# A change to a kernel

A Trainium2 kernel in Tile for eight cores. Each change is traced through the code before it is run; then its result is given, and at the end why.

## The inputs

From the reference program:

~~~python
kernel_name = 'mk_seq_preln_d1_jaxref_r8_f9361c'
~~~

The reference program's inputs, by name, type and shape, before any split over the cores:

~~~text
L0_attn_hidden_states: bfloat16 [4, 512, 512]
L0_attn_q_weight: bfloat16 [512, 512]
L0_attn_q_scale: bfloat16 [512]
L0_attn_k_weight: bfloat16 [128, 512]
L0_attn_k_scale: bfloat16 [128]
L0_attn_v_weight: bfloat16 [128, 512]
L0_attn_v_scale: bfloat16 [128]
L0_attn_o_weight: bfloat16 [512, 512]
L0_attn_o_scale: bfloat16 [512]
L0_ffn_w1: bfloat16 [1792, 512]
L0_ffn_mean_w1: bfloat16 [1792, 512]
L0_ffn_w2: bfloat16 [512, 1792]
L0_ffn_mean_w2: bfloat16 [512, 1792]
L0_ffn_w3: bfloat16 [1792, 512]
L0_ffn_mean_w3: bfloat16 [1792, 512]
~~~

## The kernel

This version passes the check below.

~~~python
from contextlib import ExitStack
import concourse.bass as bass
from concourse import masks, mybir
AX = ("core_a", "core_b", "hbm")
G8 = [list(range(8))]
F32 = mybir.dt.float32
BF = mybir.dt.bfloat16
F16 = mybir.dt.float16
ALU = mybir.AluOpType
ACT = mybir.ActivationFunctionType
X = mybir.AxisListType.X
HID = 512
INTER = 1792
SHI = INTER // 8
MSC = 256.0
TB = 2.0**50
TS = 2.0**50
def input_shard_spec():
    return {
        "L0_attn_hidden_states": (("core_a", "core_b"), None, None),
        "L0_attn_o_weight": (AX, None),
        "L0_attn_o_scale": (AX,),
        "L0_ffn_w1": (AX, None),
        "L0_ffn_mean_w1": (AX, None),
        "L0_ffn_w3": (AX, None),
        "L0_ffn_mean_w3": (AX, None),
        "L0_ffn_w2": (AX, None),
        "L0_ffn_mean_w2": (AX, None),
    }
def kernel(tc, ins, outs):
    nc = tc.nc
    out = outs[0]
    A = {k.replace("L0_attn_", "").replace("L0_ffn_", "f_"): v for k, v in ins.items()}
    ENG = mybir.EngineType
    with ExitStack() as es:
        const = es.enter_context(tc.sbuf_pool(name="const", bufs=1))
        wk2 = es.enter_context(tc.sbuf_pool(name="wk2", bufs=2))
        wkp = es.enter_context(tc.sbuf_pool(name="wkp", bufs=20))
        psx = es.enter_context(tc.psum_pool(name="psx", bufs=3))
        pmm = es.enter_context(tc.psum_pool(name="pmm", bufs=3))
        psm = es.enter_context(tc.psum_pool(name="psm", bufs=1))
        pss = es.enter_context(tc.psum_pool(name="pss", bufs=1))
        es.enter_context(tc.manual_schedule(engines={ENG.PE, ENG.Activation, ENG.DVE, ENG.Pool, ENG.SP}))
        x = A["hidden_states"]
        x_all = const.tile([128, 4, HID], BF, name="x_all")
        wn = const.tile([128, 6, HID], BF, name="wn")
        xv = x[0].rearrange("(t p) f -> p t f", p=128)
        qv = A["q_weight"][:, :].rearrange("(t p) f -> p t f", p=128)
        scb = const.tile([128, 8], BF, name="scb")
        nc.sync.dma_start(out=x_all[:, 0:2, :], in_=xv[:, 0:2, :])
        nc.scalar.dma_start(out=wn[:, 4, :], in_=A["k_weight"][:, :])
        nc.sync.dma_start(out=x_all[:, 2:4, :], in_=xv[:, 2:4, :])
        nc.sync.dma_start(out=wn[:, 0:2, :], in_=qv[:, 0:2, :])
        nc.scalar.dma_start(out=scb[:, 4:5], in_=A["k_scale"][:].rearrange("(p o) -> p o", o=1))
        nc.sync.dma_start(out=scb[:, 0:4], in_=A["q_scale"][:].rearrange("(t p) -> p t", p=128))
        nc.sync.dma_start(out=wn[:, 2:4, :], in_=qv[:, 2:4, :])
        fw = const.tile([112, 2, 2, HID], BF, name="fw")
        fm = const.tile([112, 2, 2, HID], BF, name="fm")
        for w, nm in ((0, "1"), (1, "3")):
            nc.sync.dma_start(out=fw[:, w, :, :], in_=A["f_w" + nm][:, :].rearrange("(c p) f -> p c f", p=112))
            nc.sync.dma_start(out=fm[:, w, :, :], in_=A["f_mean_w" + nm][:, :].rearrange("(c p) f -> p c f", p=112))
        fw2 = const.tile([128, 896], BF, name="fw2")
        fm2 = const.tile([128, 896], BF, name="fm2")
        nc.sync.dma_start(out=fw2[:], in_=A["f_w2"][:, :].rearrange("h (two f) -> (h two) f", two=2))
        nc.sync.dma_start(out=fm2[:], in_=A["f_mean_w2"][:, :].rearrange("h (two f) -> (h two) f", two=2))
        nc.sync.dma_start(out=wn[:, 5, :], in_=A["v_weight"][:, :])
        nc.sync.dma_start(out=scb[:, 5:6], in_=A["v_scale"][:].rearrange("(p o) -> p o", o=1))
        wo = const.tile([64, HID], BF, name="wo")
        nc.sync.dma_start(out=wo[:], in_=A["o_weight"][:, :])
        nc.sync.dma_start(out=scb[:64, 6:7], in_=A["o_scale"][:].rearrange("(p o) -> p o", o=1))
        wz = const.tile([128, 512], BF, name="wz")
        nc.vector.memset(wz[:].bitcast(F32), 0.0)
        half = const.tile([128, 1], F32, name="half")
        nc.vector.memset(half[:], -0.5)
        selq = const.tile([128, 2, 4, 4, 32], F16, name="selq")
        nc.vector.memset(selq[:].rearrange("p t r j s -> p (t r j s)").bitcast(F32), 0.0)
        selk = const.tile([128, 8, 32], F16, name="selk")
        nc.vector.memset(selk[:].rearrange("p g s -> p (g s)").bitcast(F32), 0.0)
        mpads = []
        for i in range(4):
            mp = const.tile([128, 4, 128], BF, name=f"mpad{i}")
            nc.vector.memset(mp[:].rearrange("p r s -> p (r s)").bitcast(F32), 0.0)
            mpads.append(mp)
        pid = nc.vector.partition_id()
        dume = const.tile([128, 1], F32, name="dume")
        nc.scalar.activation(out=dume[:], in_=half[:], func=ACT.Exp)
        id16 = const.tile([128, 128], F16, name="id16")
        masks.make_identity(nc, id16[:])
        WqT = const.tile([128, 2, 4, 4, 4, 32], F16, name="WqT")
        WkT = const.tile([128, 4, 8, 32], F16, name="WkT")
        nc.gpsimd.memset(WkT[:].rearrange("p k g s -> p (k g) s")[:, :, 16:32].bitcast(F32), 0.0)
        nc.gpsimd.memset(WqT[:].rearrange("p a k r j s -> p (a k r j) s")[:, :, 16:32].bitcast(F32), 0.0)
        idb = const.tile([128, 128], BF, name="idb")
        nc.vector.tensor_copy(out=idb[:], in_=id16[:])
        kb = const.tile([128, 1], F32, name="kb")
        idr = id16[:].rearrange("p (j s) -> p j s", s=32)
        nc.vector.tensor_reduce(out=kb[:], in_=idr[:, :, 16:17], axis=mybir.AxisListType.XY, op=ALU.add)
        nc.vector.tensor_scalar(out=kb[:], in0=kb[:], scalar1=MSC, scalar2=None, op0=ALU.mult)
        nc.vector.tensor_copy(out=selk[:, :, 0:16], in_=id16[:].rearrange("p (g s) -> p g s", s=16))
        for tp in range(2):
            for jl in range(2):
                nc.vector.tensor_copy(out=selq[:, tp, :, 2 * tp + jl, 0:16],
                                      in_=id16[:, jl * 64:(jl + 1) * 64].rearrange("p (r s) -> p r s", s=16))
        for i in range(6):
            wps = psx.tile([128, 512], F32, name="wps", tag="ex")
            nc.tensor.matmul(wps[:], lhsT=wz[:, 0:128], rhs=wz[:], start=True, stop=True)
        xnT = const.tile([128, 4, 512], F16, name="xnT")
        asum = const.tile([128, 8], F32, name="asum")
        cs = const.tile([128, 8], F32, name="cs")
        ch = const.tile([128, 8], F16, name="ch")
        WvT = const.tile([128, 4, 128], F16, name="WvT")
        def stats(xt, nm):
            st = wk2.tile([128, 6], F32, name="st" + nm)
            nc.vector.bn_stats(out=st[:], in_=xt)
            return st
        def rstd2(sts, nm):
            n = len(sts)
            mv = wk2.tile([128, n, 2], F32, name="mv" + nm)
            for i, st in enumerate(sts):
                nc.vector.bn_aggr(out=mv[:, i, :], in_=st[:])
            ve = wk2.tile([128, n], F32, name="ve" + nm)
            nc.vector.tensor_scalar(out=ve[:], in0=mv[:, :, 1], scalar1=1e-5, scalar2=None, op0=ALU.add)
            rs = wk2.tile([128, n], F32, name="rs" + nm)
            nc.gpsimd.tensor_tensor(out=rs[:], in0=ve[:], in1=half[:].to_broadcast([128, n]), op=ALU.pow)
            return mv, rs
        def wabs(t):
            src, n = (wn[:, t, :], 128) if t < 6 else (wo[:], 64)
            junk = wk2.tile([128, HID], BF, name="junk")
            nc.scalar.activation(out=junk[:n], in_=src, func=ACT.Abs, accum_out=asum[:n, t:t + 1])
        def wscale(lo, hi, n=128):
            nc.vector.scalar_tensor_tensor(out=cs[:n, lo:hi], in0=asum[:n, lo:hi], scalar=HID * 1e-8,
                                           in1=scb[:n, lo:hi], op0=ALU.max, op1=ALU.mult)
        idp = idb[:].rearrange("p (j r s) -> p r j s", j=2, r=4)
        def wtrans(t):
            if t == 4:
                tp = psx.tile([128, 4, 128], BF, name="wtp", tag="ex")
                for k in range(4):
                    nc.tensor.transpose(tp[:, k, :], wn[:, t, k * 128:(k + 1) * 128], idb[:])
                nc.scalar.activation(out=WkT[:].rearrange("p k g s -> p (k g) s")[:, :, 0:16],
                                     in_=tp[:].rearrange("p k (e s) -> p (k e) s", s=16), func=ACT.Sign)
            else:
                tp = psx.tile([128, 4, 4, 2, 16], F32, name="wtq", tag="ex")
                for k in range(4):
                    nc.tensor.matmul(tp[:, k], lhsT=wn[:, t, k * 128:(k + 1) * 128], rhs=idp, start=True, stop=True)
                j0 = 2 * (t % 2)
                nc.scalar.activation(out=WqT[:, t // 2].rearrange("p k r j s -> p (k r) j s")[:, :, j0:j0 + 2, 0:16],
                                     in_=tp[:].rearrange("p k r j s -> p (k r) j s"), func=ACT.Sign)
        sgs, Ds = {}, {}
        def wsat(t, dt):
            n = 128 if t < 6 else 64
            sg = const.tile([128, HID], dt, name=f"sg{t}")
            nc.gpsimd.tensor_scalar(out=sg[:n], in0=(wn[:, t, :] if t < 6 else wo[:]), scalar1=TS, scalar2=TS,
                                    op0=ALU.mult, op1=ALU.mult)
            sgs[t] = sg
        def wsg(t):
            n = 128 if t < 6 else 64
            nc.vector.tensor_scalar(out=sgs[t][:n], in0=sgs[t][:n], scalar1=1.0, scalar2=-1.0, op0=ALU.min, op1=ALU.max)
        def wD(t, dt):
            n = 128 if t < 6 else 64
            wscale(t, t + 1, n)
            D = const.tile([128, 128], dt, name=f"D{t}")
            idt = idb if dt == BF else id16
            nc.vector.tensor_scalar(out=D[:n, :n], in0=idt[:n, :n], scalar1=cs[:n, t:t + 1], scalar2=1.0 / HID,
                                    op0=ALU.mult, op1=ALU.mult)
            Ds[t] = D
        def wT(t, dst):
            n = 128 if t < 6 else 64
            tp = psm.tile([128, 4, n], F32, name=f"dtp{t}", tag="mx")
            for k in range(4):
                nc.tensor.matmul(tp[:, k, :], lhsT=sgs[t][:n, k * 128:(k + 1) * 128], rhs=Ds[t][:n, :n], start=True,
                                 stop=True)
            nc.scalar.copy(out=dst[:], in_=tp[:])
        cqk = const.tile([128, 2, 4], F32, name="cqk")
        ckp = const.tile([128, 2], F32, name="ckp")
        def kscale():
            wscale(4, 5)
            nc.vector.tensor_scalar(out=ch[:, 4:5], in0=cs[:, 4:5], scalar1=1.0 / HID, scalar2=None, op0=ALU.mult)
            ps = psm.tile([128, 2], F32, name="ckps", tag="mx")
            for a in range(2):
                nc.tensor.matmul(ps[:, a:a + 1], lhsT=selk[:, 4 * a:4 * a + 4, :].rearrange("p g s -> p (g s)"),
                                 rhs=ch[:, 4:5], start=True, stop=True)
            nc.vector.tensor_copy(out=ckp[:], in_=ps[:])
        def qsc_a(a):
            wscale(2 * a, 2 * a + 2)
            nc.vector.tensor_scalar(out=ch[:, 2 * a:2 * a + 2], in0=cs[:, 2 * a:2 * a + 2], scalar1=1.0 / HID, scalar2=None,
                                    op0=ALU.mult)
        def qsc_b(a):
            ps = psm.tile([128, 4], F32, name="cqps", tag="mx")
            for r in range(4):
                for tp in range(2):
                    nc.tensor.matmul(ps[:, r:r + 1], lhsT=selq[:, tp, r].rearrange("p j s -> p (j s)"),
                                     rhs=ch[:, 2 * a + tp:2 * a + tp + 1], start=tp == 0, stop=tp == 1)
            nc.vector.tensor_scalar(out=cqk[:, a, :], in0=ps[:], scalar1=0.25, scalar2=ckp[:, a:a + 1],
                                    op0=ALU.mult, op1=ALU.mult)
        def xnorm(t, mv, rs, i):
            xn = const.tile([128, HID], F16, name=f"xn{t}")
            nc.vector.tensor_scalar(out=xn[:], in0=x_all[:, t, :], scalar1=mv[:, i, 0:1], scalar2=rs[:, i:i + 1],
                                    op0=ALU.subtract, op1=ALU.mult)
            return xn
        def xtrans(t, xn):
            tp = pmm.tile([128, 4, 128], F16, name="tp", tag="mm")
            for k in range(4):
                nc.tensor.transpose(tp[:, k, :], xn[:, k * 128:(k + 1) * 128], id16[:])
            return tp
        def xevac(t, tp, act):
            dst = xnT[:, :, t * 128:(t + 1) * 128]
            if act:
                nc.scalar.copy(out=dst, in_=tp[:])
            else:
                nc.vector.tensor_copy(out=dst, in_=tp[:])
        KT = const.tile([128, 2, 512], F16, name="KT")
        KTm = const.tile([128, 2, 4, 512], F16, name="KTm")
        for a in range(2):
            nc.gpsimd.memset(KTm[:, a].rearrange("p j k -> p (j k)").bitcast(F32), 0.0)
        JO = (2, 3, 0, 1)
        def kproj(a, h, pool, tag):
            ps = pool.tile([128, 256], F32, name="kps", tag=tag)
            c = slice(h * 256, (h + 1) * 256)
            for k in range(4):
                nc.tensor.matmul(ps[:], lhsT=WkT[:, k, 4 * a:4 * a + 4, :].rearrange("p j s -> p (j s)"),
                                 rhs=xnT[:, k, c], start=k == 0, stop=k == 3)
            return ps
        KT = const.tile([128, 2, 512], F16, name="KT")
        def kevac(a, h, ps, act):
            o = KT[:, a, h * 256:(h + 1) * 256]
            if act:
                nc.scalar.activation(out=o, in_=ps[:], func=ACT.Identity, bias=kb[:])
            else:
                nc.vector.tensor_scalar(out=o, in0=ps[:], scalar1=kb[:], scalar2=None, op0=ALU.add)
        def kmask(a):
            for j in JO:
                g = slice(32 * j, 32 * j + 32)
                nc.gpsimd.tensor_copy(out=KTm[g, a, j, :], in_=KT[g, a, :])
        QT = const.tile([128, 2, 4, 256], F16, name="QT")
        xo = const.tile([128, 4, 256], F16, name="xo")
        def qproj(a, r, pool, tag):
            ps = pool.tile([128, 256], F32, name="qps", tag=tag)
            for k in range(4):
                nc.tensor.matmul(ps[:], lhsT=WqT[:, a, k, r].rearrange("p j s -> p (j s)"), rhs=xo[:, k, :],
                                 start=k == 0, stop=k == 3)
            nc.scalar.activation(out=QT[:, a, r, :], in_=ps[:], func=ACT.Copy, scale=cqk[:, a, r:r + 1])
        V = const.tile([128, 4, 8, 17], BF, name="V")
        vps = {}
        def vproj(pool, tag, ts):
            if ts[0] == 0:
                vpt = pool.tile([128, 4, 128], F32, name="vps", tag=tag)
                vps[0] = vpt
            ps = vps[0]
            for t in ts:
                for k in range(4):
                    nc.tensor.matmul(ps[:, t, :], lhsT=xnT[:, k, t * 128:(t + 1) * 128], rhs=WvT[:, k, :],
                                     start=k == 0, stop=k == 3)
            if ts[-1] == 3:
                nc.scalar.copy(out=V[:, :, :, 0:16], in_=ps[:].rearrange("p t (g d) -> p t g d", d=16))
        def warm(n):
            for i in range(n):
                wps = psm.tile([128, 512], F32, name="wps2", tag="mx")
                nc.tensor.matmul(wps[:], lhsT=wz[:, 0:128], rhs=wz[:], start=True, stop=True)
        wabs(4)
        wtrans(4)
        warm(2)
        s0 = stats(x_all[:, 0, :], "a")
        s1 = stats(x_all[:, 1, :], "b")
        mv0, rs0 = rstd2([s0, s1], "a")
        s2 = stats(x_all[:, 2, :], "c")
        s3 = stats(x_all[:, 3, :], "d")
        mv1, rs1 = rstd2([s2, s3], "b")
        wtrans(0)
        warm(2)
        wabs(0)
        wabs(1)
        kscale()
        xn0 = xnorm(0, mv0, rs0, 0)
        xn1 = xnorm(1, mv0, rs0, 1)
        tp0 = xtrans(0, xn0)
        tp1 = xtrans(1, xn1)
        xevac(0, tp0, True)
        xevac(1, tp1, True)
        xn2 = xnorm(2, mv1, rs1, 0)
        xn3 = xnorm(3, mv1, rs1, 1)
        wtrans(1)
        tp2 = xtrans(2, xn2)
        tp3 = xtrans(3, xn3)
        xevac(2, tp2, False)
        xevac(3, tp3, False)
        k0 = kproj(0, 0, psm, "mx")
        nc.vector.tensor_copy(out=xo[:], in_=xnT[:, :, bass.ds((pid % 2) * 256, 256)])
        qsc_a(0)
        k1 = kproj(0, 1, psx, "ex")
        kevac(0, 0, k0, True)
        kevac(0, 1, k1, False)
        qsc_b(0)
        wabs(5)
        qproj(0, 0, pmm, "mm")
        W13 = const.tile([128, 8, INTER], BF, name="W13")
        W2 = const.tile([128, 8, 14, 64], BF, name="W2")
        Wo = const.tile([128, 8, 4, 64], BF, name="Wo")
        sW13 = const.tile([128, 8, SHI], BF, name="sW13")
        sW2 = const.tile([128, 14, 64], BF, name="sW2")
        sWo = const.tile([128, 4, 64], BF, name="sWo")
        every = const.tile([128, 8, 8], F32, name="every")
        d = const.tile([112, 2, 2, HID], BF, name="d")
        d2 = const.tile([128, 896], BF, name="d2")
        co = const.tile([128, 4], F32, name="co")
        sd = const.tile([112, 2, 2, HID], BF, name="sd")
        sd2 = const.tile([128, 896], BF, name="sd2")
        nco = const.tile([128, 4], F32, name="nco")
        flat = lambda ap: ap.rearrange("p c f -> p (c f)")
        ones = const.tile([128, 128], F32, name="ones")
        nc.gpsimd.memset(ones[:], 1.0)
        part = const.tile([128, 8], F32, name="part")
        nc.gpsimd.memset(part[:], 0.0)
        nc.gpsimd.memset(V[:, :, :, 16:17], 1.0)
        def fp_d(w):
            a, b, o, t = (fw[:, w], fm[:, w], d[:, w], sd[:, w]) if w < 2 else (fw2[:], fm2[:], d2[:], sd2[:])
            nc.gpsimd.tensor_tensor(out=o, in0=a, in1=b, op=ALU.subtract)
            nc.gpsimd.tensor_scalar(out=t, in0=o, scalar1=TB, scalar2=TB, op0=ALU.mult, op1=ALU.mult)
        fp_d(0)
        kmask(0)
        wsat(5, BF)
        wsat(6, BF)
        fp_d(1)
        fp_d(2)
        pidg = nc.gpsimd.partition_id()
        x_own = const.tile([128, 2, HID], BF, name="x_own")
        def xown():
            nc.gpsimd.tensor_copy(out=x_own[:], in_=x_all[:, bass.ds((pidg % 2) * 2, 2), :])
        def fp_abs(w, h):
            n, m = (112, 512) if w < 2 else (128, 448)
            src = (flat(d[:, w]) if w < 2 else d2[:])[:, h * m:(h + 1) * m]
            jf = wk2.tile([128, 512], BF, name="junkf")
            nc.scalar.activation(out=jf[:n, :m], in_=src, func=ACT.Abs, accum_out=part[:n, 4 * h + w:4 * h + w + 1])
        def fp_x():
            with tc.collective(replica_groups=G8, shared_outs=[every[:]], sems=1) as cc:
                (s0,) = cc.sems
                inc = cc.remote_dma_broadcast_einops(every[:], part[:], remote_sem=s0, repeat="R p f -> S p R f")
                cc.wait_inc(s0, inc, acquire=[every[:]])
        tot = const.tile([128, 4], F32, name="tot")
        def fp_tot():
            nc.vector.tensor_reduce(out=tot[:], in_=every[:].rearrange("p r (h f) -> p f r h", h=2), axis=mybir.AxisListType.XY, op=ALU.add)
        def fp_coef():
            cps = psm.tile([128, 4], F32, name="cps", tag="mx")
            nc.tensor.matmul(cps[:], lhsT=ones[:], rhs=tot[:], start=True, stop=True)
            nc.vector.tensor_scalar(out=co[:], in0=cps[:], scalar1=1.0 / (HID * INTER), scalar2=None, op0=ALU.mult)
            nc.vector.tensor_scalar(out=nco[:], in0=co[:], scalar1=-1.0, scalar2=None, op0=ALU.mult)
        def fp_mix(w):
            n = 112 if w < 2 else 128
            t, b = (flat(sd[:, w]), flat(fm[:, w])) if w < 2 else (sd2[:], fm2[:])
            nc.vector.tensor_scalar(out=t, in0=t, scalar1=co[:n, w:w + 1], scalar2=nco[:n, w:w + 1], op0=ALU.min,
                                    op1=ALU.max)
            nc.gpsimd.tensor_tensor(out=t, in0=t, in1=b, op=ALU.add)
        def fp_w(w, b):
            tp = psm.tile([128, 2, SHI], BF, name="ftp", tag="mx")
            for kl in range(2):
                k = 2 * b + kl
                for c in range(2):
                    nc.tensor.transpose(tp[:, kl, c * 112:(c + 1) * 112], sd[:, w, c, k * 128:(k + 1) * 128],
                                        idb[:112, :112])
            nc.scalar.copy(out=sW13[:, w * 4 + 2 * b:w * 4 + 2 * b + 2, :], in_=tp[:])
        def fp_w2(lo, hi):
            tp = psm.tile([128, hi - lo, 128], BF, name="ftp2", tag="mx")
            for c in range(lo, hi):
                nc.tensor.transpose(tp[:, c - lo, :], sd2[:, c * 128:(c + 1) * 128], idb[:])
            nc.scalar.activation(out=sW2[:].rearrange("p (two c) h -> p two c h", two=2)[:, :, lo:hi, :],
                                 in_=tp[:].rearrange("p c (h two) -> p two c h", two=2), func=ACT.Copy, scale=0.5)
        def fp_gather():
            with tc.collective(replica_groups=G8, shared_outs=[W13[:], W2[:], Wo[:]], sems=3) as cc:
                s0, s1, s2 = cc.sems
                i2 = cc.remote_dma_broadcast_einops(Wo[:].rearrange("p r k h -> p r (k h)"),
                                                    sWo[:].rearrange("p k h -> p (k h)"), remote_sem=s2,
                                                    repeat="R p f -> S p R f")
                i0 = cc.remote_dma_broadcast_einops(W13[:], sW13[:], remote_sem=s0, repeat="R p k i -> S p k (R i)")
                i1 = cc.remote_dma_broadcast_einops(W2[:].rearrange("p r t h -> p r (t h)"),
                                                    sW2[:].rearrange("p t h -> p (t h)"), remote_sem=s1,
                                                    repeat="R p f -> S p R f")
                cc.wait_inc(s2, i2, acquire=[Wo[:]])
                cc.wait_inc(s0, i0, acquire=[W13[:]])
                cc.wait_inc(s1, i1, acquire=[W2[:]])
        shr = pss.tile([128, 512], F32, name="shr")
        Q2 = {}
        units = [(0, 0), (0, 1), (1, 0), (1, 1)]
        MROW = (0, 1, 2, 3)
        MHALF = ()
        EFULL = ()
        def M(step, jl):
            qt, a = units[step // 8]
            i = step % 4
            r = (step % 8) // 4 * 2 + i // 2
            jp = 1 - i % 2
            mp = mpads[qt * 2 + a]
            j = jp + 2 * jl
            ps = pmm.tile([128, 512], F32, name="mps", tag="mm")
            if step in MROW:
                g = slice(32 * j, 32 * j + 16)
            elif step in MHALF:
                g = slice(64 * jl, 64 * jl + 64)
            else:
                g = slice(0, 128)
            rhs = KT[g, a, :] if step in MROW else KTm[g, a, j, :]
            nc.tensor.matmul(ps[:], lhsT=QT[g, a, r, qt * 128:(qt + 1) * 128], rhs=rhs, start=True, stop=True)
            nc.vector.tensor_reduce(out=mp[:, r, 32 * j + 16:32 * j + 17], in_=ps[:], axis=X, op=ALU.max, negate=True)
        def T(hu):
            qt, a = units[hu // 2]
            rh = hu % 2
            mp = mpads[qt * 2 + a]
            mst = shr[:, 256:384].bitcast(BF).rearrange("p (r q) -> p r q", r=2)
            for rl in range(2):
                nc.tensor.transpose(mst[:, rl, :], mp[:, 2 * rh + rl, :], idb[:])
            q2 = wk2.tile([128, 2, 128], F16, name="q2")
            nc.vector.scalar_tensor_tensor(out=q2[:], in0=mst, scalar=1.0 / MSC,
                                           in1=QT[:, a, 2 * rh:2 * rh + 2, qt * 128:(qt + 1) * 128], op0=ALU.mult,
                                           op1=ALU.add)
            Q2[hu] = q2
        attn, PT, PVt = {}, {}, {}
        SP = {}
        def E_mm(e, jl, ktls):
            hu = e // 4
            a = units[hu // 2][1]
            j = e % 2 + 2 * jl
            if ktls[0] == 0:
                sps = psx.tile([128, 2, 256], F32, name="sps", tag="ex")
                SP[e, jl] = sps
            for ktl in ktls:
                kt = e % 4 // 2 * 2 + ktl
                g = slice(0, 128) if e in EFULL else slice(64 * jl, 64 * jl + 64)
                nc.tensor.matmul(SP[e, jl][:, ktl, :], lhsT=KTm[g, a, j, kt * 128:(kt + 1) * 128], rhs=Q2[hu][g],
                                 start=True, stop=True)
        def E_act(e, jl):
            p = wkp.tile([128, 2, 2, 128], BF, name="p")
            nc.scalar.activation(out=p[:].rearrange("p k r q -> p k (r q)"), in_=SP[e, jl][:], func=ACT.Exp)
            PT[e // 4, e % 2 + 2 * jl, e % 4 // 2] = p
        def ME(st):
            e = st - LAG
            m, x = st < 32, 0 <= e < 32
            pair = st in MHALF or st in MROW
            if m:
                M(st, 0)
            if m and pair:
                M(st, 1)
            if x and e in EFULL:
                E_mm(e, 0, (0, 1))
                E_act(e, 0)
            elif x:
                for ktl in range(2):
                    for jl in range(2):
                        E_mm(e, jl, (ktl,))
                for jl in range(2):
                    E_act(e, jl)
            if m and not pair:
                M(st, 1)
            if x and e in EFULL:
                E_mm(e, 1, (0, 1))
                E_act(e, 1)
        def PV(hu, j):
            a = units[hu // 2][1]
            pv = PVt[hu] = shr[:, 0:136].rearrange("p (m d) -> p m d", d=17)
            for rl in range(2):
                for kt in range(4):
                    nc.tensor.matmul(pv[:, j * 2 + rl, :], lhsT=PT[hu, j, kt // 2][:, kt % 2, rl, :],
                                     rhs=V[:, kt, 4 * a + j, :], start=kt == 0, stop=kt == 3)
        def norm(hu):
            qt, a = units[hu // 2]
            rh = hu % 2
            if qt not in attn:
                atn = wk2.tile([128, HID], BF, name="attn")
                attn[qt] = atn
            at, pv = attn[qt], PVt[hu]
            rec = wk2.tile([128, 8, 1], F32, name="rec")
            nc.vector.reciprocal(out=rec[:], in_=pv[:, :, 16:17])
            ov = at[:, a * 256:a * 256 + 256].rearrange("p (j r d) -> p j r d", r=4, d=16)[:, :, 2 * rh:2 * rh + 2, :]
            nc.vector.tensor_tensor(out=ov, in0=pv[:, :, 0:16].rearrange("p (j r) d -> p j r d", r=2),
                                    in1=rec[:].rearrange("p (j r) o -> p j r o", r=2).to_broadcast([128, 4, 2, 16]),
                                    op=ALU.mult)
        X1, HT, GG, AT, YP = {}, {}, {}, {}, {}
        def tail_a(qt, ks):
            at = attn[qt]
            if ks[0] == 0:
                atn = wk2.tile([128, 4, 128], BF, name="atT")
                AT[qt] = atn
            tp = (pmm if qt else psm).tile([128, len(ks), 128], BF, name="ttp", tag="mm" if qt else "mx")
            for i, k in enumerate(ks):
                nc.tensor.transpose(tp[:, i, :], at[:, k * 128:(k + 1) * 128], idb[:])
            nc.scalar.copy(out=AT[qt][:, ks[0]:ks[-1] + 1, :], in_=tp[:])
        def tail_y(qt, ks):
            if ks[0] == 0:
                ypt = psm.tile([128, 8, 64], F32, name="yp", tag="mx")
                YP[qt] = ypt
                nc.tensor.matmul(ypt[:].rearrange("p r h -> p (r h)"), lhsT=idb[:], rhs=x_own[:, qt, :], start=True,
                                 stop=False)
            for k in ks:
                nc.tensor.matmul(YP[qt][:], lhsT=AT[qt][:, k, :], rhs=Wo[:, :, k, :], start=False, stop=k == 3)
        def tail_b(qt):
            yp = YP[qt][:].rearrange("p r h -> p (r h)")
            mv, rs = rstd2([stats(yp, "c")], "c")
            x1 = wk2.tile([128, HID], F32, name="x1")
            nc.scalar.copy(out=x1[:], in_=yp)
            X1[qt] = x1
            return mv, rs
        HH = {}
        def tail_h(qt, mv, rs):
            h = wk2.tile([128, HID], BF, name="h")
            nc.vector.tensor_scalar(out=h[:], in0=X1[qt][:], scalar1=mv[:, 0, 0:1], scalar2=rs[:, 0:1],
                                    op0=ALU.subtract, op1=ALU.mult)
            HH[qt] = h
        def tail_c(qt):
            h = HH[qt]
            tp = psm.tile([128, 4, 128], BF, name="ttp", tag="mx")
            for k in range(4):
                nc.tensor.transpose(tp[:, k, :], h[:, k * 128:(k + 1) * 128], idb[:])
            hT = wk2.tile([128, 4, 128], BF, name="hT")
            nc.scalar.copy(out=hT[:], in_=tp[:])
            HT[qt] = hT
            G = wk2.tile([128, 14, 128], BF, name="G")
            GG[qt] = G
        def ffn(qt, m):
            hT, G = HT[qt], GG[qt]
            ps = pmm.tile([128, 2, 2, 128], F32, name="gu", tag="mm")
            for w in range(2):
                for ml in range(2):
                    it = 2 * m + ml
                    for k in range(4):
                        nc.tensor.matmul(ps[:, w, ml, :], lhsT=W13[:, w * 4 + k, it * 128:(it + 1) * 128],
                                         rhs=hT[:, k, :], start=k == 0, stop=k == 3)
            th = wk2.tile([128, 2, 128], BF, name="th")
            nc.scalar.activation(out=th[:], in_=ps[:, 0], func=ACT.Tanh, scale=0.5)
            sg = wk2.tile([128, 2, 128], F32, name="sgt")
            nc.vector.scalar_tensor_tensor(out=sg[:], in0=th[:], scalar=1.0, in1=ps[:, 0], op0=ALU.add, op1=ALU.mult)
            nc.vector.tensor_tensor(out=G[:, 2 * m:2 * m + 2, :], in0=sg[:], in1=ps[:, 1], op=ALU.mult)
        FO = {}
        def fin_mm(its):
            if its[0] == 0:
                fon = shr[:].rearrange("p (r h) -> p r h", r=8)
                FO[0] = fon
            for it in its:
                nc.tensor.matmul(FO[0], lhsT=GG[0][:, it, :], rhs=W2[:, :, it, :], start=it == 0, stop=it == 13)
        of = out[:, :, :].rearrange("b (hf qt q) f -> qt q (b hf) f", hf=2, qt=2)
        def send(qt, o, c0, n):
            oal = const.tile([128, 8, n], BF, name=f"oall{qt}_{c0}")
            with tc.collective(replica_groups=G8, shared_outs=[oal[:]], sems=1) as cc:
                (s0,) = cc.sems
                inc = cc.remote_dma_broadcast_einops(oal[:], o[:], remote_sem=s0, repeat="R p f -> S p R f")
                cc.wait_inc(s0, inc, acquire=[oal[:]])
            nc.sync.dma_start(out=of[qt, :, :, c0:c0 + n], in_=oal[:])
        def fin_out():
            o = const.tile([128, HID], BF, name="o0")
            nc.vector.tensor_tensor(out=o[:], in0=FO[0].rearrange("p r h -> p (r h)"), in1=X1[0][:], op=ALU.add)
            send(0, o, 0, HID)
        def fin_parts(parts):
            os_, oals, c0 = [], [], 0
            for n in parts:
                os_.append((c0, const.tile([128, n], BF, name=f"oh{c0}")))
                oals.append(const.tile([128, 8, n], BF, name=f"oall1_{c0}"))
                c0 += n
            with tc.collective(replica_groups=G8, shared_outs=[oal[:] for oal in oals], sems=len(parts)) as cc:
                incs = []
                for (c0, o), oal, sem, n in zip(os_, oals, cc.sems, parts):
                    fo = pmm.tile([128, n // 64, 64], F32, name="foh", tag="mm")
                    for it in range(14):
                        nc.tensor.matmul(fo[:], lhsT=GG[1][:, it, :], rhs=W2[:, c0 // 64:(c0 + n) // 64, it, :],
                                         start=it == 0, stop=it == 13)
                    nc.vector.tensor_tensor(out=o[:], in0=fo[:].rearrange("p r h -> p (r h)"),
                                            in1=X1[1][:, c0:c0 + n], op=ALU.add)
                    incs.append(cc.remote_dma_broadcast_einops(oal[:], o[:], remote_sem=sem, repeat="R p f -> S p R f"))
                for (c0, o), oal, sem, n, inc in zip(os_, oals, cc.sems, parts, incs):
                    cc.wait_inc(sem, inc, acquire=[oal[:]])
                    nc.sync.dma_start(out=of[1, :, :, c0:c0 + n], in_=oal[:])
        rest, mr = {}, {}
        LAG = 6
        F = {}
        def at_step(st, *fs):
            F.setdefault(st, []).extend(fs)
        def stash(dct, key, fn):
            dct[key] = fn()
        def k1p(h, pool, tag):
            kevac(1, h, kproj(1, h, pool, tag), True)
        at_step(0, lambda: qproj(0, 1, psm, "mx"), lambda: wtrans(2), lambda: wabs(2))
        at_step(1, lambda: qproj(0, 2, psx, "ex"), lambda: fp_abs(0, 0))
        at_step(2, lambda: wtrans(3), lambda: k1p(0, psm, "mx"), lambda: wabs(3), lambda: wsg(5))
        at_step(3, lambda: qproj(0, 3, psm, "mx"), lambda: qsc_a(1), lambda: fp_abs(0, 1), lambda: wD(5, BF))
        at_step(4, lambda: k1p(1, psx, "ex"), lambda: qsc_b(1), lambda: kmask(1), lambda: fp_abs(1, 0))
        at_step(5, lambda: qproj(1, 0, psm, "mx"), lambda: fp_abs(1, 1))
        at_step(6, lambda: wT(5, WvT))
        at_step(7, lambda: qproj(1, 1, psm, "mx"), lambda: fp_abs(2, 0))
        at_step(8, lambda: vproj(psm, "mx", (0, 1)))
        at_step(9, lambda: vproj(psm, "mx", (2, 3)), lambda: fp_abs(2, 1), fp_x, xown)
        at_step(10, lambda: qproj(1, 2, psm, "mx"))
        at_step(11, lambda: wabs(6), lambda: wsg(6))
        at_step(12, lambda: qproj(1, 3, psm, "mx"), fp_tot)
        at_step(13, fp_coef)
        at_step(14, lambda: fp_mix(0), lambda: wD(6, BF))
        at_step(15, lambda: fp_mix(1), lambda: wT(6, sWo))
        at_step(16, lambda: fp_mix(2), lambda: fp_w(0, 0))
        at_step(17, lambda: fp_w(0, 1))
        at_step(18, lambda: fp_w(1, 0))
        at_step(19, lambda: fp_w(1, 1))
        at_step(20, lambda: fp_w2(0, 4))
        at_step(21, lambda: fp_w2(4, 7), fp_gather)
        for hu in range(7):
            o = 4 * hu + LAG
            at_step(o + 4, lambda hu=hu: PV(hu, 0), lambda hu=hu: PV(hu, 1))
            at_step(o + 5, lambda hu=hu: PV(hu, 2), lambda hu=hu: PV(hu, 3))
            at_step(o + 6, lambda hu=hu: norm(hu))
        at_step(23, lambda: tail_a(0, (0, 1)))
        at_step(25, lambda: tail_a(0, (2, 3)))
        at_step(26, lambda: tail_y(0, (0, 1, 2, 3)), lambda: stash(mr, 0, lambda: tail_b(0)))
        at_step(27, lambda: tail_h(0, *mr[0]))
        at_step(28, lambda: tail_c(0))
        at_step(29, lambda: ffn(0, 0))
        at_step(31, lambda: ffn(0, 1))
        at_step(33, lambda: ffn(0, 2))
        at_step(34, lambda: ffn(0, 3))
        at_step(35, lambda: ffn(0, 4))
        at_step(36, lambda: tail_a(1, (0, 1)))
        at_step(37, lambda: tail_y(1, (0, 1)), lambda: PV(7, 0), lambda: PV(7, 2), lambda: PV(7, 1), lambda: PV(7, 3),
                lambda: norm(7),  lambda: ffn(0, 5), lambda: tail_a(1, (2, 3)),  lambda: ffn(0, 6), lambda: tail_y(1, (2, 3)),
                lambda: stash(mr, 1, lambda: tail_b(1)),  lambda: fin_mm(range(0, 10)),
                lambda: tail_h(1, *mr[1]), lambda: tail_c(1), lambda: fin_mm(range(10, 14)), lambda: fin_out())
        for m in range(7):
            at_step(46, lambda m=m: ffn(1, m))
        at_step(47, lambda: fin_parts((256, 256)))
        for st in range(48):
            ME(st)
            if st % 4 == 0 and 4 <= st <= 32:
                T(st // 4 - 1)
            for f in F.get(st, []):
                f()
~~~

## The check

Each version is built for the chip and then run in the instruction-level simulator with its race detector on. The run must end, and the outputs must be finite and agree with the reference within bounds. A version can fail by a data race, a semaphore race, a deadlock, NaN or inf, wrong values, a read of memory that it has not written, or a refusal by the build. The simulator fills memory that was never written with NaN and refuses most reads of bytes that still belong to an earlier tile. Tile gives a tile its slot at its first write; tiles of one tag take their slots in the order in which the code first writes them, while other ready work may be reordered; a deadlock over slots is found when the kernel is built.

## Change 1, to the kernel above

~~~diff
--- before.py
+++ after.py
@@ -380,8 +380,6 @@
         Q2 = {}
         units = [(0, 0), (0, 1), (1, 0), (1, 1)]
         MROW = (0, 1, 2, 3)
-        MHALF = ()
-        EFULL = ()
         def M(step, jl):
             qt, a = units[step // 8]
             i = step % 4
@@ -392,8 +390,6 @@
             ps = pmm.tile([128, 512], F32, name="mps", tag="mm")
             if step in MROW:
                 g = slice(32 * j, 32 * j + 16)
-            elif step in MHALF:
-                g = slice(64 * jl, 64 * jl + 64)
             else:
                 g = slice(0, 128)
             rhs = KT[g, a, :] if step in MROW else KTm[g, a, j, :]
@@ -422,35 +418,30 @@
                 SP[e, jl] = sps
             for ktl in ktls:
                 kt = e % 4 // 2 * 2 + ktl
-                g = slice(0, 128) if e in EFULL else slice(64 * jl, 64 * jl + 64)
+                g = slice(64 * jl, 64 * jl + 64)
                 nc.tensor.matmul(SP[e, jl][:, ktl, :], lhsT=KTm[g, a, j, kt * 128:(kt + 1) * 128], rhs=Q2[hu][g],
                                  start=True, stop=True)
         def E_act(e, jl):
             p = wkp.tile([128, 2, 2, 128], BF, name="p")
             nc.scalar.activation(out=p[:].rearrange("p k r q -> p k (r q)"), in_=SP[e, jl][:], func=ACT.Exp)
             PT[e // 4, e % 2 + 2 * jl, e % 4 // 2] = p
-        def ME(st):
-            e = st - LAG
-            m, x = st < 32, 0 <= e < 32
-            pair = st in MHALF or st in MROW
-            if m:
-                M(st, 0)
-            if m and pair:
+        def E(e):
+            for ktl in range(2):
+                for jl in range(2):
+                    E_mm(e, jl, (ktl,))
+            for jl in range(2):
+                E_act(e, jl)
+        def ME(st, es, mid):
+            pair = st in MROW
+            M(st, 0)
+            if pair:
                 M(st, 1)
-            if x and e in EFULL:
-                E_mm(e, 0, (0, 1))
-                E_act(e, 0)
-            elif x:
-                for ktl in range(2):
-                    for jl in range(2):
-                        E_mm(e, jl, (ktl,))
-                for jl in range(2):
-                    E_act(e, jl)
-            if m and not pair:
+            for e in es:
+                E(e)
+            for f in mid:
+                f()
+            if not pair:
                 M(st, 1)
-            if x and e in EFULL:
-                E_mm(e, 1, (0, 1))
-                E_act(e, 1)
         def PV(hu, j):
             a = units[hu // 2][1]
             pv = PVt[hu] = shr[:, 0:136].rearrange("p (m d) -> p m d", d=17)
@@ -595,32 +586,61 @@
         at_step(19, lambda: fp_w(1, 1))
         at_step(20, lambda: fp_w2(0, 4))
         at_step(21, lambda: fp_w2(4, 7), fp_gather)
-        for hu in range(7):
+        for hu in range(6):
             o = 4 * hu + LAG
             at_step(o + 4, lambda hu=hu: PV(hu, 0), lambda hu=hu: PV(hu, 1))
             at_step(o + 5, lambda hu=hu: PV(hu, 2), lambda hu=hu: PV(hu, 3))
             at_step(o + 6, lambda hu=hu: norm(hu))
         at_step(23, lambda: tail_a(0, (0, 1)))
         at_step(25, lambda: tail_a(0, (2, 3)))
-        at_step(26, lambda: tail_y(0, (0, 1, 2, 3)), lambda: stash(mr, 0, lambda: tail_b(0)))
+        at_step(26, lambda: tail_y(0, (2, 3)), lambda: stash(mr, 0, lambda: tail_b(0)))
         at_step(27, lambda: tail_h(0, *mr[0]))
         at_step(28, lambda: tail_c(0))
         at_step(29, lambda: ffn(0, 0))
-        at_step(31, lambda: ffn(0, 1))
-        at_step(33, lambda: ffn(0, 2))
-        at_step(34, lambda: ffn(0, 3))
-        at_step(35, lambda: ffn(0, 4))
-        at_step(36, lambda: tail_a(1, (0, 1)))
-        at_step(37, lambda: tail_y(1, (0, 1)), lambda: PV(7, 0), lambda: PV(7, 2), lambda: PV(7, 1), lambda: PV(7, 3),
-                lambda: norm(7),  lambda: ffn(0, 5), lambda: tail_a(1, (2, 3)),  lambda: ffn(0, 6), lambda: tail_y(1, (2, 3)),
-                lambda: stash(mr, 1, lambda: tail_b(1)),  lambda: fin_mm(range(0, 10)),
-                lambda: tail_h(1, *mr[1]), lambda: tail_c(1), lambda: fin_mm(range(10, 14)), lambda: fin_out())
-        for m in range(7):
-            at_step(46, lambda m=m: ffn(1, m))
-        at_step(47, lambda: fin_parts((256, 256)))
-        for st in range(48):
-            ME(st)
-            if st % 4 == 0 and 4 <= st <= 32:
+        ESCHED = {e + LAG: [e] for e in range(24)}
+        ESCHED.update({28: [22, 23], 29: [24], 30: [25, 26], 31: [27]})
+        MID = {}
+        MID[26] = [lambda: tail_y(0, (0, 1))]
+        for st in range(32):
+            ME(st, ESCHED.get(st, []), MID.get(st, []))
+            if st % 4 == 0 and st:
                 T(st // 4 - 1)
             for f in F.get(st, []):
                 f()
+        norm(5)
+        ffn(0, 1)
+        T(7)
+        PV(6, 0)
+        PV(6, 2)
+        ffn(0, 2)
+        E(28)
+        PV(6, 1)
+        PV(6, 3)
+        E(29)
+        norm(6)
+        ffn(0, 3)
+        E(30)
+        ffn(0, 4)
+        E(31)
+        tail_a(1, (0, 1))
+        PV(7, 0)
+        PV(7, 2)
+        tail_y(1, (0, 1))
+        ffn(0, 5)
+        PV(7, 1)
+        PV(7, 3)
+        norm(7)
+        ffn(0, 6)
+        tail_a(1, (2, 3))
+        fin_mm(range(0, 2))
+        tail_y(1, (2, 3))
+        mr[1] = tail_b(1)
+        fin_mm(range(2, 10))
+        tail_h(1, *mr[1])
+        fin_mm(range(10, 12))
+        tail_c(1)
+        fin_mm(range(12, 14))
+        fin_out()
+        for m in range(7):
+            ffn(1, m)
+        fin_parts((256, 256))
~~~

### Trace

1. The diff, hunk by hunk.
 - `MHALF`, `EFULL` and their branches go: the slice `g` in `M` and `E_mm`.
 - `E(e)` is new and `ME` takes `(st, es, mid)`: tag `ex` (psx, 3 slots), tag `mm` (pmm, 3 slots), `p` (wkp, 20 slots).
 - The PV loop shrinks from 7 to 6 values of `hu`; bank `shr`.
 - `tail_y(0, ...)` splits over `MID[26]` and `F[26]`; the one `mx` slot of psm.
 - `ESCHED` gives E's steps; the main loop ends at 32.
 - The steps from 32 on become straight-line code: `norm(5)`, `T(7)`, `PV(6..7)`, `E(28..31)`, `ffn`, `tail_*`, `fin_*`.

2. Do the removed branches change any operand? Both tuples were empty, so `M` took `slice(0, 128)` outside `MROW`, and `E_mm` took `slice(64 * jl, 64 * jl + 64)`. The same slices remain. For steps 0 to 3, `pair` is still true and both M calls come first. The old `else` order M0, E, M1 is kept, with `mid` placed before M1. No operand differs.

3. Is every e issued exactly once? `{e + LAG: [e] for e in range(24)}` gives steps 6..29. The update overwrites 28 with [22, 23] and 29 with [24], and adds 30: [25, 26] and 31: [27]. Entry 29 had held 23, which moves to 28. So the loop covers 0..27, and `E(28)`..`E(31)` follow by hand. All 32 appear once.

4. Is `Q2[hu]` present before each E? `T(st // 4 - 1)` runs after `ME(st)`, at 4, 8, ..., 28, giving T(0)..T(6). First trip: E(0) at step 6, with T(0) at 4. Middle: E(20) at 26, with T(5) at 24; the advanced E(23) at 28 also uses T(5). Last in the loop: E(24) at 29, with T(6) at 28. E(28) needs `Q2[7]`, and `T(7)` stands before it. T(7) reads `mp` rows 2 and 3 of unit 3, made by M steps 28..31, all issued. The dictionary reads are all met.

5. Slots of `q2` (2): T(6) takes the slot of Q2[4], whose last reader E(19) is at step 25. T(7) takes that of Q2[5], whose last reader E(23) is at step 28. Both readers precede on PE, so no instruction waits on a later one.

6. Does `PV` ever read a missing `PT`? `E_act` stores key `(e // 4, e % 2 + 2 * jl, e % 4 // 2)`, so j = 0 and 2 need the even e of a unit, and j = 1 and 3 the odd ones. PV(5, 0) and PV(5, 1) at step 30 need e = 20..23, issued by 28. PV(6,0) and PV(6,2) need 24 and 26, from steps 29 and 30. PV(6,1) and PV(6,3) need 25 and 27, from 30 and 31. PV(7,0) and PV(7,2) come after E(28) and E(30); PV(7,1) and PV(7,3) after E(29) and E(31). Every key exists.

7. Slots of `p`: each E writes two tiles. Before step 28, PV(4, ·) at 26 and 27 has read all of hu 4. Live counts: hu 5 complete, 8; after E(24), 10; after E(25) and E(26), 14; PV(5,0/1) leaves 10; E(27) makes 12; PV(5,2/3) leaves 8. The peak is 14 of 20. Under strict rotation, the tile numbered 63 takes the place of 43, which belongs to hu 5 and has been read. There is room either way.

8. Can two E calls in one step jam `ex`? E(22) fills two of three slots. E(23) takes the third, and its second tile waits for an exp of E(22), already earlier on ScalarE. That exp writes a free `p` slot and needs nothing later from PE. No cycle.

9. The split `tail_y(0)`. `AT[0]` is filled by tail_a at 23 and 25; norm(3), which feeds chunks 2 and 3, is at 24. At 26, the mid call allocates `ypt` after the step 25 copy has released `mx`, and issues the identity matmul with `start=True` and k = 0, 1. Then M(26,1) writes another pool, and `F[26]` runs PV(4,0) and PV(4,1) in `shr`, then k = 2, 3, then `tail_b(0)`. Could another group clear the partial sum's bits? The Trainium skill's PSUM page states that a first matmul clears bits over one 2 KiB bank in the quadrants written. `ypt` is 8 × 64 × 4 = 2048 bytes, a bank of its own, and no `mx` tile is first written between the halves. The sum survives.

10. Does reading `Wo` before M(26,1) close a ring with the gather? `fp_gather` is issued at step 21 from `sWo`, `sW13` and `sW2`, all produced at or before 21. `cc.wait_inc(s2, i2, acquire=[Wo[:]])` precedes the read. The sends need nothing from step 26 on any core, so PE can only wait a while.

11. The `norm` calls. The loop puts norm(5) at 26 + 6 = 32, which never runs from `F`; the explicit `norm(5)` replaces it. It precedes PV(6,0), which overwrites `shr` columns 0:136. `norm(6)` follows all four PV(6) calls and precedes PV(7,0). `norm(7)` follows all of PV(7). No other `F` key is 32 or above, so nothing else is lost.

12. `shr` is shared by `pv` (0:136), `mst` (256:384) and `FO` (0:512). T(7) writes `mst` before PV(6); each PV group runs its four kt without interruption, so clears from later groups touch only finished sums. Is q2's VectorE read against PV's PE write unordered? Both use the one tile `shr`, and Tile serializes a same-bank pair of engines within a tensor. `fin_mm(range(0, 2))` starts after norm(7), and nothing else writes `shr` before it = 13, though its accumulation is now cut into four pieces. Only it == 0 carries start.

13. Tail tags. `tail_y(1, (0, 1))` holds `mx`; ffn and `tail_a(1, ...)` use `mm`, and PV uses `shr`, so `mx` is untouched until `tail_b(1)` has read it; `tail_c(1)` comes later. In `mm`, each gu or ttp tile is evacuated by ScalarE or VectorE code written directly after it, so a three-slot turn never waits on a later line. tail_a(1, (0,1)) reads columns 0:256, written by norm(4) at 28 and norm(5); tail_a(1, (2,3)) needs norm(6) and norm(7), both earlier.

14. FFN and output. `tail_c(0)` at 28 makes `GG[0]`; ffn(0,0) is at 29 and ffn(0,1)..(0,6) follow by hand, so m = 0..6 are complete before `fin_mm` reads it = 0..13. ffn(0,6) is issued before the first fin_mm. `tail_h(1)` uses `mr[1]`, now assigned directly. `tail_c(1)` sets `HT[1]` and `GG[1]` before the seven `ffn(1, m)`. `fin_out()` and `fin_parts((256, 256))` keep their order, so collectives are issued alike on all cores.

15. Names: the parameter `es` shadows the ExitStack only inside `ME`; `E` collides with nothing, and `LAG` is defined before `ESCHED`. No new tile or shape is introduced.

16. Weighing: the change reorders the same arithmetic. The riskiest access is the accumulation into `ypt` split around M(26,1) and PV(4); it is closed by `psm.tile([128, 8, 64], F32, name="yp", tag="mx")`, a whole bank with no other `mx` user between. Next is E(24) on Q2[6], closed by T(6) at step 28. No fault was found; the forecast is a pass.

Verdict before the run: it passes the check (chance of passing: 92 in 100).

### Result

The version passed the check.

## Why change 1 passed

A near version produced NaN or inf:

~~~text
concourse.bass_interp.WorkerFailure: Worker process crashed during simulation: 1 (exit code 1), 2 (exit code 1), 3 (exit code 1), 4 (exit code 1), 5 (exit code 1), 6 (exit code 1), 7 (exit code 1), 8 (exit code 1)
Worker 1 raised bass_rust.NonfiniteError: ttp_1502 has 16384 nan elements, 50%
(The other workers' errors are in this exception's `raised`, and on stderr.)
~~~

From that version to this one:

~~~diff
--- before.py
+++ after.py
@@ -587,5 +587,5 @@
         at_step(20, lambda: fp_w2(0, 4))
         at_step(21, lambda: fp_w2(4, 7), fp_gather)
-        for hu in range(7):
+        for hu in range(6):
             o = 4 * hu + LAG
             at_step(o + 4, lambda hu=hu: PV(hu, 0), lambda hu=hu: PV(hu, 1))
@@ -608,4 +608,5 @@
             for f in F.get(st, []):
                 f()
+        norm(5)
         ffn(0, 1)
         T(7)
~~~

The change ends the step loop at 32, so anything registered at 32 or later is lost. `norm(hu)` is registered at `o + 6`. For hu = 5, o is 26, giving step 32, one past the last step. The explicit `norm(5)` before `ffn(0, 1)` replaces it. It also stands before `PV(6, 0)`, the first of the four PV(6) calls that together overwrite the `shr` columns 0:136 that `norm(5)` reads.

The near version lacks that call. hu = 5 is unit (1, 0) with rh = 1, so `norm(5)` writes rows 2 and 3 of each j in `attn[1]` columns 0:256: 4 × 2 × 16 = 128 columns. `attn` has two slots and `attn[1]` takes the second, so those columns were never written, and the simulator fills such memory with NaN.

The message fits `tail_a(1, (0, 1))`, whose `ttp` is [128, 2, 128], 32768 elements: 128 × 128 = 16384 NaN is 50%. In the [128, 4, 128] `ttp` of `tail_c` the same count would be 25%. The deciding rule, that the simulator fills memory that was never written with NaN, comes from the stated check; the missing write is in the code.

On a chip. No chip run of this version is shown, and a pass in the simulator leaves that open.

The trace in hindsight. The forecast was right. Step 11 decided it: it places norm(5) at "26 + 6 = 32, which never runs from `F`", and names the explicit call that replaces it. Step 13 adds that columns 0:256 come from norm(4) and norm(5), which is where the near version's NaN appeared. One detail of step 11 is wrong: `PV(6, 0)` alone writes `shr` columns 0:34 (two groups of 17), and only the four PV(6) calls together cover 0:136; the ordering it argues for is unaffected. The pass supports, for the simulator, the split accumulation into `ypt` that step 16 ranked riskiest, and the slot turns of `p`, `ex` and `mm`; the near version's message concerns neither. No step rested on left-out lines.

To carry over. When a step loop is shortened and its tail is written out by hand, compute the registered step of every deferred call and check that each one past the new end reappears before its first reader and before its source is overwritten.
